# A change to a kernel

A Trainium2 kernel in Tile for eight cores. Each change is traced through the code before it is run; then its result is given, and at the end why.

## The inputs

From the reference program:

~~~python
kernel_name = 'mk_adj_resnorm_d2_adj_256_554312'
~~~

The reference program's inputs, by name, type and shape, before any split over the cores:

~~~text
x: bfloat16 [128, 128, 256]
adj: bfloat16 [128, 128, 128]
L0_gnn_W_t: bfloat16 [256, 256]
L0_gnn_b_t: bfloat16 [256]
L0_gnn_W_h: bfloat16 [256, 256]
L0_gnn_theta: bfloat16 [256, 256]
L1_gnn_w_se: bfloat16 [3, 256]
L1_gnn_b_se: bfloat16 [3]
L1_gnn_conv1_w: bfloat16 [256, 256, 1]
L1_gnn_bn1_g: bfloat16 [256]
L1_gnn_bn1_b: bfloat16 [256]
L1_gnn_bn1_m: bfloat16 [256]
L1_gnn_bn1_v: bfloat16 [256]
L1_gnn_conv2_w: bfloat16 [256, 256, 17]
L1_gnn_bn2_g: bfloat16 [256]
L1_gnn_bn2_b: bfloat16 [256]
L1_gnn_bn2_m: bfloat16 [256]
L1_gnn_bn2_v: bfloat16 [256]
L1_gnn_w_msg: bfloat16 [256, 256]
L1_gnn_b_msg: bfloat16 [256]
L1_gnn_w_ih: bfloat16 [768, 512]
L1_gnn_b_ih: bfloat16 [768]
L1_gnn_w_hh: bfloat16 [768, 256]
L1_gnn_b_hh: bfloat16 [768]
~~~

## The kernel

This version passes the check below. Parts that the changes do not touch are left out, as marked.

~~~python
from types import SimpleNamespace
import concourse.bass as bass
from concourse import mybir
from concourse.libnrt import PhysicalAddress, logical_to_physical_core_id
from concourse.masks import make_identity
from concourse.replica_groups import get_dma_mask_from_physical
BF = mybir.dt.bfloat16
F32 = mybir.dt.float32
ACT = mybir.ActivationFunctionType
ALU = mybir.AluOpType
AX = mybir.AxisListType
PSB = {"A": 3, "X": 1, "Y": 1, "Z": 1, "B": 2}
G = 4
NG = 4
DEL = 0.25
EPS = 1e-5
def input_shard_spec():
    ax = ("core_a", "core_b", "hbm")
    return {
        "x": (ax, None, None), "adj": (ax, None, None),
        "L1_gnn_conv2_w": (None, "hbm", None),
        "L1_gnn_w_ih": (ax, None), "L1_gnn_w_hh": (ax, None),
    }
def kernel(tc, ins, outs):
    nc = tc.nc
    V, S, P, T, SY = nc.vector, nc.scalar, nc.gpsimd, nc.tensor, nc.sync
    out = outs[0][:, :, :]
    I = {k: v[tuple(slice(None) for _ in v.shape)] for k, v in ins.items()}
    with (
        tc.sbuf_pool(name="const", bufs=1) as cp,
        tc.sbuf_pool(name="work", bufs=2) as wp,
        tc.sbuf_pool(name="small", bufs=3) as sp,
        tc.psum_pool(name="ps", bufs=1) as pp,
    ):
        def psf(name="pf", tag="A"):
            return pp.tile([128, 512], F32, tag=tag, name=name, bufs=PSB[tag])
        def psb(name="pb", tag="A"):
            return pp.tile([128, 1024], BF, tag=tag, name=name, bufs=PSB[tag])
        nat = tc.sbuf_pool(name="nat", bufs=1)
        np_ = nat.__enter__()
        RW = cp.tile([128, 8, 1088], BF, name="RW")
        SW = cp.tile([128, 8, 1280], BF, name="SW")
        W16 = cp.tile([128, 2, 256], BF, name="W16")
        GWr = np_.tile([128, 8, 576], BF, name="GWr")
        GW = cp.tile([128, 6, 768], BF, name="GW")
        land = [nc.dram_tensor(f"land{g}", [7, 128, G * 256], BF)[:, :, :] for g in range(NG - 1)]
        lands = [cp.tile([128, 7, 2, 256], BF, name=f"lands{h}") for h in range(2)]
        spid = S.partition_id()
        vpid = V.partition_id()
        xg, ag = [], []
        for g in range(NG):
            xg.append(cp.tile([128, G, 256], BF, name=f"x{g}"))
            ag.append(cp.tile([128, G, 128], BF, name=f"adj{g}"))
        def load_group(g, q=SY):
            q.dma_start(out=xg[g][:], in_=I["x"][g * G:(g + 1) * G].rearrange("b n d -> n b d"))
            q.dma_start(out=ag[g][:], in_=I["adj"][g * G:(g + 1) * G].rearrange("b n m -> n b m"))
        w2n = np_.tile([128, 2, 128 * 17], BF, name="w2n")
        thWh = cp.tile([128, 2, 512], BF, name="thWh")
        Wt = cp.tile([128, 2, 256], BF, name="Wt")
        gwn = np_.tile([96, 768], BF, name="gwn")
        w1n = np_.tile([128, 2, 256], BF, name="w1n")
        wmn = np_.tile([128, 2, 256], BF, name="wmn")
        wsn = np_.tile([128, 256], BF, name="wsn")
        btr = cp.tile([128, 256], BF, name="btr")
        ones0 = cp.tile([128, 128], BF, name="ones0")
        onec = cp.tile([128, 1], BF, name="onec")
        negdel = cp.tile([128, 1], BF, name="negdel")
        halfneg = cp.tile([128, 16], F32, name="halfneg")
        ident = cp.tile([128, 128], BF, name="ident")
        vec = {}
        def loadvec(q, nm, n):
            t = cp.tile([128, n], BF, name="v_" + nm)
            q.dma_start(out=t[:], in_=I["L1_gnn_" + nm].rearrange("(j p) -> p j", p=128))
            vec[nm] = t
        warm = cp.tile([128, 512], BF, name="warm")
        V.memset(warm[:], 0.0)
        V.memset(btr[:], 0.0)
        V.memset(onec[:], 1.0)
        V.memset(ones0[:], 0.0)
        V.memset(ones0[0:1, :], 1.0)
        V.memset(negdel[:], -DEL)
        bsr = cp.tile([128, 3], BF, name="bsr")
        V.memset(bsr[:], 0.0)
        mean = cp.tile([128, 128], BF, name="mean")
        V.memset(mean[:], -1.0 / 256)
        unit = cp.tile([128, 128], BF, name="unit")
        V.memset(unit[:], 0.0)
        V.memset(unit[0:1, :], 1.0 / (256 * DEL))
        posdel = cp.tile([128, 1], F32, name="posdel")
# ... lines 90 to 94 left out
        S.dma_start(out=ag[0][:], in_=I["adj"][0:G].rearrange("b n m -> n b m"))
        SY.dma_start(out=thWh[:, :, 0:256], in_=I["L0_gnn_theta"].rearrange("(k p) e -> p k e", p=128))
        S.dma_start(out=thWh[:, :, 256:512], in_=I["L0_gnn_W_h"].rearrange("(k p) e -> p k e", p=128))
# ... lines 98 to 107 left out
        SY.dma_start(out=w2n[:, 1], in_=I["L1_gnn_conv2_w"][128:256].rearrange("o c t -> o (c t)"))
        load_group(1)
        SY.dma_start(out=w1n[:], in_=I["L1_gnn_conv1_w"].rearrange("(j p) c t -> p j (c t)", p=128))
        SY.dma_start(out=gwn[:, 0:512], in_=I["L1_gnn_w_ih"][:, :])
# ... lines 112 to 114 left out
        loadvec(SY, "b_ih", 6)
        def rsqrt(dst, src, n):
            P.tensor_tensor(out=dst, in0=src, in1=halfneg[:, 0:n], op=ALU.pow)
        cc_ctx = tc.collective(replica_groups=[list(range(8))], shared_outs=[RW[:], SW[:], GWr[:], lands[0][:], lands[1][:]] + land, sems=4 + NG)
        cc = cc_ctx.__enter__()
        SL = "R p f -> S p R f"
        phs, Ut, UT1, UT2 = [], [], [], []
        for i in range(2):
            t = cp.tile([128, 2, G, 4, 38], BF, name=f"ph{i}")
            V.memset(t[:].rearrange("p k b f n -> p (k b f) n")[:, :, 0:2], 0.0)
            V.memset(t[:].rearrange("p k b f n -> p (k b f) n")[:, :, 34:38], 0.0)
            phs.append(t)
            t = cp.tile([128, G, 128], BF, name=f"Ut{i}")
            V.memset(t[:], 0.0)
            V.memset(t[:, :, 5:7], 1.0)
            V.memset(t[:, :, 35:37], 1.0)
            Ut.append(t)
            t = cp.tile([128, 512], BF, name=f"UT1{i}")
            V.memset(t[:], 0.0)
            UT1.append(t)
            t = cp.tile([128, 512], BF, name=f"UT2{i}")
            V.memset(t[:], 0.0)
            UT2.append(t)
        K = tc.keep_in_program_order
        w2r = np_.tile([128, 2, 5, 128], BF, name="w2r")
        why = "the index is below 8, so its half is below 4"
        vtap = nc.s_assert_within(vpid >> 1, 0, 3, skip_runtime_bounds_check_because=why) * 4
        scol = nc.s_assert_within(spid >> 1, 0, 3, skip_runtime_bounds_check_because=why) * 64
        def pick_taps(ob):
            wv = w2n[:].rearrange("p k (c t) -> p k t c", t=17)
            V.tensor_copy(out=w2r[:, ob, 0:4], in_=wv[:, ob, bass.ds(vtap, 4)])
            V.tensor_copy(out=w2r[:, ob, 4], in_=wv[:, ob, 16])
        def share_raw():
            rw = np_.tile([128, 1088], BF, name="rw")
            pt, p16 = psb("w2p"), psb("w16")
            for ob in range(2):
                for t in range(4):
                    T.transpose(pt[:, t * 256 + ob * 128:t * 256 + (ob + 1) * 128], w2r[:, ob, t], ident[:])
                T.transpose(p16[:, ob * 128:(ob + 1) * 128], w2r[:, ob, 4], ident[:])
            S.copy(out=rw[:, 0:1024], in_=pt[:])
            S.copy(out=rw[:, 1024:1088], in_=p16[:, bass.ds(scol, 64)])
            return cc.remote_dma_broadcast_einops(RW[:], rw[:], remote_sem=cc.sems[0], repeat=SL)
        def share_sums():
            sw = np_.tile([128, 1280], BF, name="sw")
            for i, qs in enumerate((((0, 2), (1, 3)), ((0, 1), (2, 3)), ((0, 1, 2, 3),))):
                pq = psf("sums", "XYZ"[i])
                for q, taps in enumerate(qs):
                    for ob in range(2):
                        for t in taps:
                            T.matmul(pq[:, q * 256 + ob * 128:q * 256 + (ob + 1) * 128], lhsT=w2r[:, ob, t], rhs=ident[:], start=t == taps[0], stop=t == taps[-1])
                n = len(qs) * 256
                S.copy(out=sw[:, i * 512:i * 512 + n], in_=pq[:, 0:n])
            cc.remote_dma_broadcast_einops(SW[:], sw[:], remote_sem=cc.sems[1], repeat=SL)
        def share_gru():
            pt = psb("gwp", "B")
            for k in range(6):
                K(T.transpose(pt[:, k * 96:(k + 1) * 96], gwn[:, k * 128:(k + 1) * 128], ident[0:96, 0:96]))
            gw = np_.tile([128, 576], BF, name="gw")
            K(S.copy(out=gw[:], in_=pt[:, 0:576]))
            cc.remote_dma_broadcast_einops(GWr[:], gw[:], remote_sem=cc.sems[2], repeat=SL)
        def share_wait(inc):
            cc.wait_inc(cc.sems[0], inc, acquire=[RW[:]], expected_ns=6500)
            cc.wait_inc(cc.sems[1], inc, acquire=[SW[:]], expected_ns=7000)
            cc.wait_inc(cc.sems[2], inc, acquire=[GWr[:]], expected_ns=7000)
        def merge_tap16():
            K(S.copy(out=W16[:].rearrange("p k (v o) -> p k v o", v=4),
                   in_=RW[:, :, 1024:1088].rearrange("p (v k) o -> p k v o", k=2)))
        def merge_weights():
            for k in range(6):
                K(V.tensor_copy(out=GW[:, k].rearrange("p (r o) -> p r o", r=8), in_=GWr[:, :, k * 96:(k + 1) * 96]))
        def rawW(t, kb, ob):
            if t == 16:
                return W16[:, kb, ob * 128:(ob + 1) * 128]
            o = (t % 4) * 256 + ob * 128
            return RW[:, (t // 4) * 2 + kb, o:o + 128]
        def sumW(q, v, kb, ob):
            if v == 4:
                return rawW(16, kb, ob)
            return SW[:, 2 * v + kb, q * 256 + ob * 128:q * 256 + (ob + 1) * 128]
        def gruW(k, j):
            return GW[:, k, j * 128:(j + 1) * 128]
        sc, bb = {}, {}
        b1 = cp.tile([128, 2], F32, name="b1")
        b2 = cp.tile([128, 2], F32, name="b2")
        w1T = cp.tile([128, 2, 256], BF, name="w1T")
        wmT = cp.tile([128, 2, 256], BF, name="wmT")
        wsT = cp.tile([128, 2, 128], BF, name="wsT")
        def bn_consts(k):
            ve = cp.tile([128, 2], F32, name="ve" + k)
            K(P.tensor_scalar(out=ve[:], in0=vec[f"bn{k}_v"][:], scalar1=EPS, scalar2=None, op0=ALU.add))
            rs = cp.tile([128, 2], F32, name="rs" + k)
            rsqrt(rs[:], ve[:], 2)
            sc[k] = cp.tile([128, 2], F32, name="sc" + k)
            P.tensor_tensor(out=sc[k][:], in0=rs[:], in1=vec[f"bn{k}_g"][:], op=ALU.mult)
            t1 = cp.tile([128, 2], F32, name="t1" + k)
            P.tensor_tensor(out=t1[:], in0=sc[k][:], in1=vec[f"bn{k}_m"][:], op=ALU.mult)
            bb[k] = cp.tile([128, 2], F32, name="bb" + k)
            P.tensor_tensor(out=bb[k][:], in0=vec[f"bn{k}_b"][:], in1=t1[:], op=ALU.subtract)
        def fold_biases():
            def fold_bias(w, bias_ap, n, e):
                npart = w.shape[0]
                sm = sp.tile([npart, n], F32, tag="fsm", name="fsm")
                be = sp.tile([npart, n], F32, tag="fbe", name="fbe")
                be2 = sp.tile([npart, n], F32, tag="fbe2", name="fbe2")
                e.tensor_reduce(out=sm[:], in_=w, axis=AX.X, op=ALU.add)
                e.tensor_scalar(out=be[:], in0=sm[:], scalar1=-DEL, scalar2=None, op0=ALU.mult)
                e.tensor_tensor(out=be2[:], in0=be[:], in1=bias_ap, op=ALU.add)
                for q in range(n):
                    e.tensor_scalar(out=be[:, q:q + 1], in0=be2[:, q:q + 1], scalar1=1.0 / (256 * DEL), scalar2=None, op0=ALU.mult)
                    e.tensor_scalar(out=w[:, q], in0=w[:, q], scalar1=be[:, q:q + 1], scalar2=None, op0=ALU.add)
            return lambda: fold_bias(wmn[:], vec["b_msg"][:], 2, V)
        def transposes(srcs, dst_flat, tag="B"):
            pt = psb("wtp", tag)
            for q, s_ in enumerate(srcs):
                T.transpose(pt[:, q * 128:(q + 1) * 128], s_, ident[:])
            S.copy(out=dst_flat, in_=pt[:, 0:len(srcs) * 128])
        def conv1_weights():
            transposes([w1n[:, ob, kb * 128:(kb + 1) * 128] for kb in range(2) for ob in range(2)],
                       w1T[:].rearrange("p k o -> p (k o)"))
            pw = psf("w1s", "Z")
            for ob in range(2):
                for kb in range(2):
                    T.matmul(pw[:, ob:ob + 1], lhsT=w1T[:, kb, ob * 128:(ob + 1) * 128], rhs=negdel[:], start=kb == 0, stop=kb == 1)
            return pw
        def conv1_bias(pw):
            V.tensor_tensor(out=b1[:], in0=pw[:, 0:2], in1=sc["1"][:], op=ALU.mult)
            V.tensor_tensor(out=b1[:], in0=b1[:], in1=bb["1"][:], op=ALU.add)
        def conv2_bias():
            bn_consts("2")
            P.tensor_scalar(out=b2[:], in0=bb["2"][:], scalar1=DEL, scalar2=None, op0=ALU.subtract)
        def msg_weights():
            transposes([wmn[:, ob, kb * 128:(kb + 1) * 128] for kb in range(2) for ob in range(2)],
                       wmT[:].rearrange("p k o -> p (k o)"))
            transposes([wsn[:, kb * 128:(kb + 1) * 128] for kb in range(2)], wsT[:].rearrange("p k o -> p (k o)"))
            pf = psf("fse", "X")
            for kb in range(2):
                T.matmul(pf[:, 0:3], lhsT=mean[:], rhs=wsT[:, kb, 0:3], start=kb == 0, stop=False)
            T.matmul(pf[:, 0:3], lhsT=unit[:], rhs=bsr[:], start=False, stop=True)
            return lambda: V.tensor_tensor(out=wsT[:, :, 0:3], in0=wsT[:, :, 0:3], in1=pf[:, 0:3].unsqueeze(1).broadcast_to([128, 2, 3]), op=ALU.add)
        brz = cp.tile([128, 4], F32, name="brz")
        bhn = cp.tile([128, 2], F32, name="bhn")
        hbhn = cp.tile([128, 2], F32, name="hbhn")
        bin_ = cp.tile([128, 2], F32, name="bin")
        def gru_bias():
            pw = psf("hhs", "B")
            for j in range(6):
                for kb in range(2):
                    T.matmul(pw[:, j:j + 1], lhsT=gruW(4 + kb, j), rhs=negdel[:], start=kb == 0, stop=kb == 1)
            bs_ = sp.tile([128, 6], F32, tag="bsum", name="bsum")
            V.tensor_tensor(out=bs_[:], in0=pw[:, 0:6], in1=vec["b_hh"][:], op=ALU.add)
            V.tensor_copy(out=bhn[:], in_=bs_[:, 4:6])
            V.tensor_scalar(out=hbhn[:], in0=bs_[:, 4:6], scalar1=0.5, scalar2=None, op0=ALU.mult)
            K(V.tensor_copy(out=bin_[:], in_=vec["b_ih"][:, 4:6]))
            V.tensor_tensor(out=brz[:], in0=bs_[:, 0:4], in1=vec["b_ih"][:, 0:4], op=ALU.add)
            V.tensor_scalar(out=brz[:], in0=brz[:], scalar1=0.5, scalar2=None, op0=ALU.mult)
        def norm_coeffs(mv, eps):
            rs = sp.tile([128, G], F32, tag="rs", name="rs")
            ve = sp.tile([128, G], F32, tag="ve", name="ve")
            V.tensor_scalar(out=ve[:], in0=mv[:, :, 1], scalar1=eps, scalar2=None, op0=ALU.add)
            rsqrt(rs[:], ve[:], G)
            nb = sp.tile([128, G], F32, tag="nb", name="nb")
            V.scalar_tensor_tensor(out=nb[:], in0=mv[:, :, 0], scalar=-1.0, in1=rs[:], op0=ALU.mult, op1=ALU.mult)
            return rs, nb
        def stageL0(g):
            start = g < 2
            x, a = xg[g], ag[g]
            fl = lambda t: t[:].rearrange("p b d -> p (b d)")
            xT = wp.tile([128, 2, 512], BF, tag="xT", name="xT")
            aT = wp.tile([128, 512], BF, tag="aT", name="aT", bufs=4)
            dege = sp.tile([128, G], F32, tag="dege", name="dege")
            nrm = sp.tile([128, G], F32, tag="nrm", name="nrm")
            fs = wp.tile([128, G, 256], BF, tag="fs", name="fs")
            het = wp.tile([128, G, 256], BF, tag="het", name="het")
            tg = wp.tile([128, G, 256], BF, tag="tg", name="tg")
            gate = wp.tile([128, G, 256], BF, tag="gate", name="gate")
            s1 = wp.tile([128, G, 256], BF, tag="s1", name="s1")
            h2 = lambda t, h: t[:, 2 * h:2 * h + 2].rearrange("p b d -> p (b d)")
            m = SimpleNamespace(x=x, aT=aT, het=het, gate=gate, s1=s1)
            def turn_x():
                pt = psb("xTp", "B")
                for kb in range(2):
                    for b in range(G):
                        T.transpose(pt[:, kb * 512 + b * 128:kb * 512 + (b + 1) * 128], x[:, b, kb * 128:(kb + 1) * 128], ident[:])
                S.copy(out=xT[:].rearrange("p k n -> p (k n)"), in_=pt[:])
            def turn_a():
                pt = psb("aTp", "B")
                for b in range(G):
                    T.transpose(pt[:, b * 128:(b + 1) * 128], a[:, b], ident[:])
                S.copy(out=aT[:], in_=pt[:, 0:512])
            def degrees():
                if g == 0:
                    deg = sp.tile([128, G], F32, tag="degs", name="degs")
                    V.tensor_reduce(out=deg[:], in_=a[:], axis=AX.X, op=ALU.add)
                    src = deg[:]
                else:
                    pdeg = psf("deg", "B")
                    for b in range(G):
                        T.matmul(pdeg[:, b:b + 1], lhsT=aT[:, b * 128:(b + 1) * 128], rhs=onec[:], start=True, stop=True)
                    src = pdeg[:, 0:G]
                V.tensor_scalar(out=dege[:], in0=src, scalar1=1e-6, scalar2=None, op0=ALU.add)
            def norms():
                rsqrt(nrm[:], dege[:], G)
            def theta_wh(b, het_on_v=False):
                pf = psf("fh")
                for kb in range(2):
                    T.matmul(pf[:], lhsT=xT[:, kb, b * 128:(b + 1) * 128], rhs=thWh[:, kb], start=kb == 0, stop=kb == 1)
                S.activation(out=fs[:, b], in_=pf[:, 0:256], func=ACT.Copy, scale=nrm[:, b:b + 1])
                if het_on_v:
                    V.tensor_copy(out=het[:, b], in_=pf[:, 256:512])
                else:
                    S.copy(out=het[:, b], in_=pf[:, 256:512])
            def gates(h):
                pg = psf("gate", "XY"[h] if start else "A")
                for q in range(2):
                    b = 2 * h + q
                    dst = pg[:, q * 256:(q + 1) * 256]
                    for kb in range(2):
                        T.matmul(dst, lhsT=xT[:, kb, b * 128:(b + 1) * 128], rhs=Wt[:, kb], start=kb == 0, stop=False)
                    T.matmul(dst, lhsT=ones0[:], rhs=btr[:], start=False, stop=True)
                S.activation(out=h2(tg, h), in_=pg[:], func=ACT.Tanh, scale=0.5)
            def gate_half(h):
                V.tensor_scalar(out=h2(gate, h), in0=h2(tg, h), scalar1=0.5, scalar2=0.5, op0=ALU.mult, op1=ALU.add)
            def fhom(h):
                ph = psf("fhom", "Z" if start and h == 0 else "A")
                for q in range(2):
                    b = 2 * h + q
                    T.matmul(ph[:, q * 256:(q + 1) * 256], lhsT=aT[:, b * 128:(b + 1) * 128], rhs=fs[:, b], start=True, stop=True)
                return ph
            def mix(h, ph, qs=(0, 1)):
                for q in qs:
                    b = 2 * h + q
                    V.scalar_tensor_tensor(out=s1[:, b], in0=ph[:, q * 256:(q + 1) * 256], scalar=nrm[:, b:b + 1], in1=het[:, b], op0=ALU.mult, op1=ALU.subtract)
            def front():
                turn_x()
                turn_a()
                degrees()
                norms()
                for b in range(G):
                    theta_wh(b)
                gates(0)
                gates(1)
                V.tensor_scalar(out=fl(gate), in0=fl(tg), scalar1=0.5, scalar2=0.5, op0=ALU.mult, op1=ALU.add)
                for h in range(2):
                    mix(h, fhom(h))
            m.turn_x, m.turn_a, m.degrees, m.norms, m.theta_wh, m.gates, m.gate_half = turn_x, turn_a, degrees, norms, theta_wh, gates, gate_half
            m.fhom, m.mix, m.front = fhom, mix, front
            return m
        def stageL0b(g, m):
            x, aT, het, gate, s1 = m.x, m.aT, m.het, m.gate, m.s1
            h2 = lambda t, h: t[:, 2 * h:2 * h + 2].rearrange("p b d -> p (b d)")
            u1 = wp.tile([128, G, 256], BF, tag="tg", name="u1")
            o = wp.tile([128, G, 256], BF, tag="o", name="o")
            om = wp.tile([128, G, 256], BF, tag="gate", name="om")
            ee = wp.tile([128, G, 256], BF, tag="het", name="ee")
            rl = wp.tile([128, G, 256], BF, tag="s1", name="rl")
            qq = wp.tile([128, G, 256], BF, tag="tg", name="qq")
            yy = wp.tile([128, G, 256], BF, tag="fs", name="yy")
            x1 = wp.tile([128, G, 256], BF, tag="x1", name="x1")
            mv = sp.tile([128, G, 2], F32, tag="mv", name="mv")
            rs = sp.tile([128, G], F32, tag="rs", name="rs")
            x1T = wp.tile([128, 2, 512], BF, tag="x1T", name="x1T", bufs=4)
            n = SimpleNamespace()
            def elu_a(h):
                V.tensor_tensor(out=h2(u1, h), in0=h2(gate, h), in1=h2(s1, h), op=ALU.mult)
            def elu_b(h):
                V.tensor_tensor(out=h2(o, h), in0=h2(u1, h), in1=h2(het, h), op=ALU.add)
            def elu_c(h):
                V.tensor_scalar(out=h2(om, h), in0=h2(o, h), scalar1=0.0, scalar2=None, op0=ALU.min)
                S.activation(out=h2(ee, h), in_=h2(om, h), func=ACT.Exp)
                V.tensor_scalar(out=h2(rl, h), in0=h2(o, h), scalar1=0.0, scalar2=None, op0=ALU.max)
            def elu(h):
                elu_a(h)
                elu_b(h)
                elu_c(h)
            def residual(h, eng=P):
                eng.tensor_tensor(out=h2(qq, h), in0=h2(rl, h), in1=h2(x, h), op=ALU.add)
            def stats(h):
                V.tensor_tensor(out=h2(yy, h), in0=h2(ee, h), in1=h2(qq, h), op=ALU.add)
                sts = [sp.tile([128, 6], F32, tag="st", name="st") for _ in range(2)]
                for q in range(2):
                    V.bn_stats(out=sts[q][:], in_=yy[:, 2 * h + q])
                for q in range(2):
                    V.bn_aggr(out=mv[:, 2 * h + q], in_=sts[q][:])
                ve = sp.tile([128, 2], F32, tag="ve", name="ve")
                V.tensor_scalar(out=ve[:], in0=mv[:, 2 * h:2 * h + 2, 1], scalar1=EPS, scalar2=None, op0=ALU.add)
                return ve
            def rstd(h, ve):
                rsqrt(rs[:, 2 * h:2 * h + 2], ve[:], 2)
            def apply(h):
                for q in range(2):
                    b = 2 * h + q
                    V.tensor_scalar(out=x1[:, b], in0=yy[:, b], scalar1=mv[:, b, 0:1], scalar2=rs[:, b:b + 1], op0=ALU.subtract, op1=ALU.mult)
            pt = []
            def turn(h):
                if not pt:
                    pt.append(psb("x1Tp", "B" if g < 2 else "A"))
                for kb in range(2):
                    for b in (2 * h, 2 * h + 1):
                        T.transpose(pt[0][:, kb * 512 + b * 128:kb * 512 + (b + 1) * 128], x1[:, b, kb * 128:(kb + 1) * 128], ident[:])
            def out_half(h):
                S.activation(out=x1T[:, :, h * 256:(h + 1) * 256], in_=pt[0][:].rearrange("p (k n) -> p k n", k=2)[:, :, h * 256:(h + 1) * 256],
                             func=ACT.Identity, bias=posdel[:])
            def back():
                for h in range(2):
                    elu(h)
                    residual(h)
                    rstd(h, stats(h))
                    apply(h)
                for h in range(2):
                    turn(h)
                S.activation(out=x1T[:].rearrange("p k n -> p (k n)"), in_=pt[0][:], func=ACT.Identity, bias=posdel[:])
                return x1T, aT
            n.elu_a, n.elu_b, n.elu_c = elu_a, elu_b, elu_c
            n.elu, n.residual, n.stats, n.rstd, n.apply, n.turn, n.out_half, n.back, n.res = elu, residual, stats, rstd, apply, turn, out_half, back, (x1T, aT)
            return n
        def stageL1(g, x1T, aT):
            ph = phs[g % 2]
            pv = ph[:].rearrange("p k b f n -> p (k b) f n")
            U = Ut[g % 2]
            U1, U2 = UT1[g % 2], UT2[g % 2]
            LV = wp.tile([128, 8, 8, 36], BF, tag="LV", name="LV")
            Ae = wp.tile([128, 512], BF, tag="Ae", name="Ae")
            A = wp.tile([128, 512], BF, tag="A", name="A")
            msg = wp.tile([128, G, 256], BF, tag="msg", name="msg")
            xnT = wp.tile([128, 2, 512], BF, tag="xnT", name="xnT", bufs=3)
            D1 = wp.tile([128, 8, 38], BF, tag="D1", name="D1")
            D3 = wp.tile([128, 8, 38], BF, tag="D3", name="D3")
            m = SimpleNamespace(res=(ph, LV, x1T, xnT))
            def conv1():
                for ob in range(2):
                    pc = psf("c1")
                    for kb in range(2):
                        T.matmul(pc[:], lhsT=w1T[:, kb, ob * 128:(ob + 1) * 128], rhs=x1T[:, kb], start=kb == 0, stop=kb == 1)
                    S.activation(out=ph[:, ob, :, :, 2:34].rearrange("p b f k -> p b k f"), in_=pc[:].rearrange("p (b k f) -> p b k f", b=G, f=4),
                                 func=ACT.Relu, bias=b1[:, ob:ob + 1], scale=sc["1"][:, ob:ob + 1])
# ... lines 450 to 462 left out
            def coords():
                ps_ = psf("s")
                for b in range(G):
                    for kb in range(2):
                        T.matmul(ps_[:, b * 4:b * 4 + 3], lhsT=x1T[:, kb, b * 128:(b + 1) * 128], rhs=wsT[:, kb, 0:3], start=kb == 0, stop=kb == 1)
                V.tensor_copy(out=U[:, :, 0:3], in_=ps_[:, 0:16].rearrange("p (b k) -> p b k", k=4)[:, :, 0:3])
                P.tensor_scalar(out=U[:, :, 32:35], in0=U[:, :, 0:3], scalar1=2.0, scalar2=None, op0=ALU.mult)
                sq3 = sp.tile([128, G, 3], F32, tag="sq3", name="sq3")
                P.tensor_tensor(out=sq3[:], in0=U[:, :, 0:3], in1=U[:, :, 0:3], op=ALU.mult)
                nsq = sp.tile([128, G], F32, tag="nsq", name="nsq")
# ... lines 473 to 476 left out
            def turn_u():
                pt = psb("Up")
                for b in range(G):
                    T.transpose(pt[:, b * 128:(b + 1) * 128], U[:, b], ident[:])
                S.copy(out=U1[0:7, :], in_=pt[0:7, 0:512])
                S.copy(out=U2[0:7, :], in_=pt[32:39, 0:512])
            def dist():
                pd = psf("dist")
                for b in range(G):
                    bs = slice(b * 128, (b + 1) * 128)
                    T.matmul(pd[:, bs], lhsT=U1[:, bs], rhs=U2[:, bs], start=True, stop=True)
                S.activation(out=Ae[:], in_=pd[:], func=ACT.Exp)
                V.tensor_tensor(out=A[:], in0=Ae[:], in1=aT[:], op=ALU.mult)
            def messages():
                for h in range(2):
                    pm = psf("msg")
                    for q in range(2):
                        b = 2 * h + q
                        for kb in range(2):
                            T.matmul(pm[:, q * 256:(q + 1) * 256], lhsT=x1T[:, kb, b * 128:(b + 1) * 128], rhs=wmT[:, kb], start=kb == 0, stop=kb == 1)
                    S.activation(out=msg[:, 2 * h:2 * h + 2].rearrange("p b d -> p (b d)"), in_=pm[:], func=ACT.Relu)
            def gather():
                for ob in range(2):
                    pn = psf("nmp")
                    for b in range(G):
                        bs = slice(b * 128, (b + 1) * 128)
                        T.matmul(pn[:, bs], lhsT=msg[:, b, ob * 128:(ob + 1) * 128], rhs=A[:, bs], start=True, stop=True)
                    S.copy(out=xnT[:, ob], in_=pn[:])
            def all_():
                conv1()
                sequences()
                coords()
                turn_u()
                dist()
                messages()
                gather()
                return m.res
            m.conv1, m.sequences, m.coords, m.turn_u, m.dist, m.messages, m.gather, m.all = conv1, sequences, coords, turn_u, dist, messages, gather, all_
            return m
        def stageB(g, ph, LV, x1T, xnT):
            pv = ph[:].rearrange("p k b f n -> p (k b) f n")
            seq = {q: LV[:, q] for q in range(8)}
            seq[8] = pv[:, :, 3, 0:36]
            raw = lambda j, n: [(lambda kb, ob, t=4 * v + j: rawW(t, kb, ob)) for v in range(n)]
            sm = lambda q, n: [(lambda kb, ob, v=v: sumW(q, v, kb, ob)) for v in range(n)]
            def product(dst, taps, s_, ob):
                n = 2 * len(taps)
                i = 0
                for v, w in enumerate(taps):
                    for kb in range(2):
                        T.matmul(dst.rearrange("p (b r) -> p b r", b=G), lhsT=w(kb, ob), rhs=seq[s_][:, kb * G:(kb + 1) * G, v:v + 32],
                                 start=i == 0, stop=i == n - 1)
                        i += 1
            xcT = wb.tile([128, 2, 512], BF, tag="xcT", name="xcT")
            for ob in range(2):
                s2, bo = sc["2"][:, ob:ob + 1], b2[:, ob:ob + 1]
                X, Y, Z = psf("X", "X"), psf("Y", "Y"), psf("Z", "Z")
                qs = lambda t, q: t[:, q * 128:(q + 1) * 128]
                if g == 0:
                    product(qs(X, 0), raw(0, 5), 0, ob)
                    product(qs(X, 1), raw(1, 4), 5, ob)
                    product(qs(X, 2), raw(2, 4), 2, ob)
                    product(qs(X, 3), raw(3, 4), 7, ob)
                product(qs(Z, 0), sm(4, 5), 8, ob)
                product(qs(Y, 0), sm(0, 5), 1, ob)
                product(qs(Y, 1), sm(1, 4), 6, ob)
                product(qs(Y, 2), sm(2, 5), 3, ob)
                product(qs(Y, 3), sm(3, 4), 4, ob)
                Zs = wb.tile([128, 128], F32, tag="Zs", name="Zs")
                S.activation(out=Zs[:], in_=Z[:, 0:128], func=ACT.Identity, scale=s2, bias=bo)
                M = wb.tile([128, 2, 128], BF, tag="M", name="M")
                S.activation(out=M[:].rearrange("p c n -> p (c n)"), in_=Y[:, 256:512], func=ACT.Copy, scale=s2)
                Gs = wb.tile([128, 2, 128], BF, tag="Gs", name="Gs")
                V.scalar_tensor_tensor(out=Gs[:], in0=Y[:, 0:256].rearrange("p (a n) -> p a n", a=2), scalar=s2,
                                       in1=Zs[:].unsqueeze(1).broadcast_to([128, 2, 128]), op0=ALU.mult, op1=ALU.add)
                H = wb.tile([128, 2, 2, 128], BF, tag="H", name="H")
                V.tensor_tensor(out=H[:], in0=Gs[:].unsqueeze(1).broadcast_to([128, 2, 2, 128]),
                                in1=M[:].unsqueeze(2).broadcast_to([128, 2, 2, 128]), op=ALU.add)
                H2 = wb.tile([128, 4, G, 32], BF, tag="H2", name="H2")
                (P if g < NG - 1 else V).tensor_tensor(out=H2[:], in0=H[:].rearrange("p c a (b r) -> p (c a) b r", b=G),
                                in1=x1T[:, ob].rearrange("p (b r f) -> p f b r", b=G, f=4), op=ALU.add)
                if g:
                    product(qs(X, 0), raw(0, 5), 0, ob)
                    product(qs(X, 1), raw(1, 4), 5, ob)
                    product(qs(X, 2), raw(2, 4), 2, ob)
                    product(qs(X, 3), raw(3, 4), 7, ob)
                Rr = wb.tile([128, 512], BF, tag="Rr", name="Rr")
                V.scalar_tensor_tensor(out=Rr[:], in0=X[:], scalar=s2, in1=H2[:].rearrange("p f b r -> p (f b r)"), op0=ALU.mult, op1=ALU.add)
                S.activation(out=xcT[:, ob].rearrange("p (b r f) -> p f b r", b=G, f=4), in_=Rr[:].rearrange("p (f b r) -> p f b r", f=4, b=G), func=ACT.Relu)
            if g == NG - 1:
                last_gru(g, x1T, xnT, xcT)
                return
            trz = wb.tile([128, 4, 512], BF, tag="trz", name="trz", bufs=1)
            kxs = [(2, xnT, 0), (3, xnT, 1), (4, x1T, 0), (5, x1T, 1), (0, xcT, 0), (1, xcT, 1)]
            for ob in range(4):
                pr = psf("rz", "B")
                for i, (k, m, mk) in enumerate(kxs):
                    T.matmul(pr[:], lhsT=gruW(k, ob), rhs=m[:, mk], start=i == 0, stop=i == 5)
                S.activation(out=trz[:, ob], in_=pr[:], func=ACT.Tanh, scale=0.5, bias=brz[:, ob:ob + 1])
            rz = wb.tile([128, 4, 512], BF, tag="rzg", name="rzg")
            for q in range(2):
                V.tensor_scalar(out=rz[:, 2 * q:2 * q + 2], in0=trz[:, 2 * q:2 * q + 2], scalar1=0.5 - 0.25 * q, scalar2=0.5 + 0.25 * q, op0=ALU.mult, op1=ALU.add)
            y2 = wb.tile([128, 2, 512], BF, tag="y2", name="y2")
            for ob in range(2):
                pgh = psf("ghn", "B")
                for kb in range(2):
                    T.matmul(pgh[:], lhsT=gruW(4 + kb, 4 + ob), rhs=x1T[:, kb], start=kb == 0, stop=kb == 1)
                pgi = psf("gin", "B")
                ki = [(2, xnT, 0), (3, xnT, 1), (0, xcT, 0), (1, xcT, 1)]
                for i, (k, m, mk) in enumerate(ki):
                    T.matmul(pgi[:], lhsT=gruW(k, 4 + ob), rhs=m[:, mk], start=i == 0, stop=i == 3)
                u = wb.tile([128, 512], BF, tag="gu", name="gu")
                V.scalar_tensor_tensor(out=u[:], in0=pgh[:], scalar=bhn[:, ob:ob + 1], in1=rz[:, ob], op0=ALU.add, op1=ALU.mult)
                v = wb.tile([128, 512], BF, tag="gv", name="gv")
                V.tensor_tensor(out=v[:], in0=pgi[:], in1=u[:], op=ALU.add)
                n_ = wb.tile([128, 512], BF, tag="gn", name="gn")
                S.activation(out=n_[:], in_=v[:], func=ACT.Tanh, bias=bin_[:, ob:ob + 1])
                nD = wb.tile([128, 512], BF, tag="gu", name="nD")
                V.tensor_scalar(out=nD[:], in0=n_[:], scalar1=DEL, scalar2=None, op0=ALU.add)
                d_ = wb.tile([128, 512], BF, tag="gd", name="gd")
                V.tensor_tensor(out=d_[:], in0=x1T[:, ob], in1=nD[:], op=ALU.subtract)
                p_ = wb.tile([128, 512], BF, tag="gv", name="gp")
                P.tensor_tensor(out=p_[:], in0=rz[:, 2 + ob], in1=d_[:], op=ALU.mult)
# ... lines 600 to 604 left out
            mv = sp.tile([128, G, 2], F32, tag="mv", name="mv")
            for b in range(G):
                st = sp.tile([128, 6], F32, tag="st", name="st")
# ... lines 608 to 610 left out
            ot = wb.tile([128, G * 256], BF, tag="ot", name="ot")
# ... lines 612 to 632 left out
        def last_gru(g, x1T, xnT, xcT):
            kxs = [(4, x1T, 0), (5, x1T, 1), (2, xnT, 0), (3, xnT, 1), (0, xcT, 0), (1, xcT, 1)]
            kgi = [(2, xnT, 0), (3, xnT, 1), (0, xcT, 0), (1, xcT, 1)]
            kgh = [(4, x1T, 0), (5, x1T, 1)]
            tags = (dict(R="A", Z="A", GH="B", GI="B"), dict(R="A", Z="X", GH="Z", GI="B"))
            obs = lambda ob: slice(ob * 256, (ob + 1) * 256)
            x1m = wb.tile([128, 2, 512], BF, tag="trz", name="x1m", bufs=1)
            V.tensor_scalar(out=x1m[:], in0=x1T[:], scalar1=DEL, scalar2=None, op0=ALU.subtract)
            for h in range(2):
                hs = slice(h * 256, (h + 1) * 256)
                def acc(tag, j0, ks):
                    p = psf("g" + tag, tags[h][tag])
                    for ob in range(2):
                        for i, (k, m, mk) in enumerate(ks):
                            T.matmul(p[:, obs(ob)], lhsT=gruW(k, j0 + ob), rhs=m[:, mk, hs], start=i == 0, stop=i == len(ks) - 1)
                    return p
                pgh = acc("GH", 4, kgh)
                pr = acc("R", 0, kxs)
                pgi = acc("GI", 4, kgi)
                pz = acc("Z", 2, kxs)
                t_ = wb.tile([128, 2, 512], BF, tag="rzg", name="lt")
                rz = wb.tile([128, 512], BF, tag="Rr", name="lrz")
                ghb = wb.tile([128, 512], BF, tag="H", name="lgh")
                n_ = wb.tile([128, 512], BF, tag="gn", name="ln")
                u = wb.tile([128, 512], BF, tag="gu", name="lu")
                v = wb.tile([128, 512], BF, tag="gv", name="lv")
                d_ = wb.tile([128, 2, 256], BF, tag="gd", name="ld")
                p_ = wb.tile([128, 512], BF, tag="gv", name="lp")
                y2 = wb.tile([128, 2, 256], BF, tag="y2", name="ly")
# ... lines 662 to 676 left out
                mv = sp.tile([128, 2, 2], F32, tag="lmv", name="lmv")
                for b in range(2):
                    for kb in range(2):
                        T.transpose(py[:, b * 256 + kb * 128:b * 256 + (kb + 1) * 128], y2[:, kb, b * 128:(b + 1) * 128], ident[:])
                    st = sp.tile([128, 6], F32, tag="st", name="st")
                    V.bn_stats(out=st[:], in_=py[:, b * 256:(b + 1) * 256])
                    V.bn_aggr(out=mv[:, b], in_=st[:])
                ve = sp.tile([128, 2], F32, tag="lve", name="lve")
                V.tensor_scalar(out=ve[:], in0=mv[:, :, 1], scalar1=0.25 * EPS, scalar2=None, op0=ALU.add)
                rs = sp.tile([128, 2], F32, tag="lrs", name="lrs")
                rsqrt(rs[:], ve[:], 2)
                ot = wb.tile([128, 2, 256], BF, tag="lot", name="lot")
# ... lines 689 to 696 left out
        with tc.manual_schedule(engines={et.PE, et.Activation, et.DVE, et.Pool}):
            pw = psf("warm", "Z")
            for _ in range(6):
                T.matmul(pw[:], lhsT=warm[:, 0:128], rhs=warm[:], start=True, stop=True)
            f0, f1 = stageL0(0), stageL0(1)
            fold_msg = fold_biases()
            f0.turn_x()
            f0.degrees()
            f0.norms()
            bn_consts("1")
            f0.turn_a()
            fold_msg()
            f0.theta_wh(0, True)
# ... lines 710 to 714 left out
            f0.gates(1)
            p0 = f0.fhom(0)
            p1 = f0.fhom(1)
            k0 = stageL0b(0, f0)
            f0.gate_half(0)
            f0.mix(0, p0)
            pick_taps(1)
            inc = share_raw()
            f1.turn_x()
            k0.elu_a(0)
            f0.gate_half(1)
            k0.elu_b(0)
            f0.mix(1, p1, (0,))
            k0.elu_c(0)
            k0.residual(0)
            f0.mix(1, p1, (1,))
            k0.elu_a(1)
            f1.turn_a()
            share_sums()
            k0.elu_b(1)
            k0.elu_c(1)
            f1.degrees()
            f1.norms()
            v0 = k0.stats(0)
            k0.rstd(0, v0)
            k0.residual(1, V)
            pw = conv1_weights()
            load_group(2, S)
            share_gru()
            share_wait(inc)
            load_group(3, S)
            fold_se = msg_weights()
            v1 = k0.stats(1)
            k0.rstd(1, v1)
            conv2_bias()
            f1.theta_wh(0)
            f1.theta_wh(1)
            k0.apply(0)
            k0.turn(0)
            k0.out_half(0)
            conv1_bias(pw)
            f1.theta_wh(2)
            q0 = f1.fhom(0)
            k0.apply(1)
            k0.turn(1)
            k0.out_half(1)
            fold_se()
            f1.theta_wh(3)
            f1.mix(0, q0)
            f1.gates(0)
            f1.gate_half(0)
            l0 = stageL1(0, *k0.res)
            k1 = stageL0b(1, f1)
            k1.elu_a(0)
            l0.conv1()
            merge_tap16()
            l0.coords()
            q1 = f1.fhom(1)
            f1.gates(1)
            k1.elu_b(0)
            k1.elu_c(0)
            l0.sequences()
            k1.residual(0)
            l0.turn_u()
            f1.mix(1, q1)
            l0.messages()
            f1.gate_half(1)
            k1.elu_a(1)
            l0.dist()
            k1.elu_b(1)
            k1.elu_c(1)
            k1.residual(1)
            l0.gather()
            b[0] = l0.res
            v0 = k1.stats(0)
            k1.rstd(0, v0)
            v1 = k1.stats(1)
            k1.rstd(1, v1)
            k1.apply(0)
            k1.turn(0)
            k1.out_half(0)
            k1.apply(1)
            k1.turn(1)
            k1.out_half(1)
            merge_weights()
        a = {1: k1.res}
        a[2] = stageL0(2)
        a[2].front()
        gru_bias()
        nat.__exit__(None, None, None)
        wbp = tc.sbuf_pool(name="workb", bufs=2)
        wb = wbp.__enter__()
        for g in range(NG):
            if g + 1 < NG:
                b[g + 1] = stageL1(g + 1, *a.pop(g + 1)).all()
            if g + 3 < NG:
                a[g + 3] = stageL0(g + 3)
                a[g + 3].front()
            if g + 2 < NG:
                a[g + 2] = stageL0b(g + 2, a[g + 2]).back()
            stageB(g, *b.pop(g))
        cc_ctx.__exit__(None, None, None)
        wbp.__exit__(None, None, None)
~~~

## The check

Each version is built for the chip and then run in the instruction-level simulator with its race detector on. The run must end, and the outputs must be finite and agree with the reference within bounds. A version can fail by a data race, a semaphore race, a deadlock, NaN or inf, wrong values, a read of memory that it has not written, or a refusal by the build. The simulator fills memory that was never written with NaN and refuses most reads of bytes that still belong to an earlier tile. Tile gives a tile its slot at its first write; tiles of one tag take their slots in the order in which the code first writes them, while other ready work may be reordered; a deadlock over slots is found when the kernel is built. The race detector takes semaphore waits and drains, with what follows from them, as order. Queue order serves between TensorE's matmuls and transposes, except in the row-tile case below; on another engine it does not order a compute instruction's write after an earlier compute instruction's read, whatever the distance. It also counts as data races, when nothing orders them, two engines on one PSUM bank and 32-partition quadrant, reads included; two matmuls from different row tiles of one tiling mode into one bank and quadrant; and two Pool instructions in which different Q7 cores both read or both write the same 16 partitions, the cores being counted from each operand's start partition. A wait on an engine's compute instruction covers its earlier compute instructions. Most reads of SBUF or PSUM bytes last written under another tensor's name are refused, padding included.

## Change 1, to the kernel above

~~~diff
--- before.py
+++ after.py
@@ -41,7 +41,6 @@
         RW = cp.tile([128, 8, 1088], BF, name="RW")
         SW = cp.tile([128, 8, 1280], BF, name="SW")
         W16 = cp.tile([128, 2, 256], BF, name="W16")
-        GWr = np_.tile([128, 8, 576], BF, name="GWr")
         GW = cp.tile([128, 6, 768], BF, name="GW")
         land = [nc.dram_tensor(f"land{g}", [7, 128, G * 256], BF)[:, :, :] for g in range(NG - 1)]
         lands = [cp.tile([128, 7, 2, 256], BF, name=f"lands{h}") for h in range(2)]
@@ -61,6 +60,11 @@
         w1n = np_.tile([128, 2, 256], BF, name="w1n")
         wmn = np_.tile([128, 2, 256], BF, name="wmn")
         wsn = np_.tile([128, 256], BF, name="wsn")
+        w2r = np_.tile([128, 2, 5, 128], BF, name="w2r")
+        rw = np_.tile([128, 1088], BF, name="rw")
+        sw = np_.tile([128, 1280], BF, name="sw")
+        gw = np_.tile([128, 576], BF, name="gw")
+        GWr = np_.tile([128, 8, 576], BF, name="GWr")
         btr = cp.tile([128, 256], BF, name="btr")
         ones0 = cp.tile([128, 128], BF, name="ones0")
         onec = cp.tile([128, 1], BF, name="onec")
@@ -136,7 +140,6 @@
             V.memset(t[:], 0.0)
             UT2.append(t)
         K = tc.keep_in_program_order
-        w2r = np_.tile([128, 2, 5, 128], BF, name="w2r")
         why = "the index is below 8, so its half is below 4"
         vtap = nc.s_assert_within(vpid >> 1, 0, 3, skip_runtime_bounds_check_because=why) * 4
         scol = nc.s_assert_within(spid >> 1, 0, 3, skip_runtime_bounds_check_because=why) * 64
@@ -145,7 +148,6 @@
             V.tensor_copy(out=w2r[:, ob, 0:4], in_=wv[:, ob, bass.ds(vtap, 4)])
             V.tensor_copy(out=w2r[:, ob, 4], in_=wv[:, ob, 16])
         def share_raw():
-            rw = np_.tile([128, 1088], BF, name="rw")
             pt, p16 = psb("w2p"), psb("w16")
             for ob in range(2):
                 for t in range(4):
@@ -155,7 +157,6 @@
             S.copy(out=rw[:, 1024:1088], in_=p16[:, bass.ds(scol, 64)])
             return cc.remote_dma_broadcast_einops(RW[:], rw[:], remote_sem=cc.sems[0], repeat=SL)
         def share_sums():
-            sw = np_.tile([128, 1280], BF, name="sw")
             for i, qs in enumerate((((0, 2), (1, 3)), ((0, 1), (2, 3)), ((0, 1, 2, 3),))):
                 pq = psf("sums", "XYZ"[i])
                 for q, taps in enumerate(qs):
@@ -169,7 +170,6 @@
             pt = psb("gwp", "B")
             for k in range(6):
                 K(T.transpose(pt[:, k * 96:(k + 1) * 96], gwn[:, k * 128:(k + 1) * 128], ident[0:96, 0:96]))
-            gw = np_.tile([128, 576], BF, name="gw")
             K(S.copy(out=gw[:], in_=pt[:, 0:576]))
             cc.remote_dma_broadcast_einops(GWr[:], gw[:], remote_sem=cc.sems[2], repeat=SL)
         def share_wait(inc):
@@ -347,6 +347,8 @@
             def front():
                 turn_x()
                 turn_a()
+                front2()
+            def front2():
                 degrees()
                 norms()
                 for b in range(G):
@@ -357,7 +359,7 @@
                 for h in range(2):
                     mix(h, fhom(h))
             m.turn_x, m.turn_a, m.degrees, m.norms, m.theta_wh, m.gates, m.gate_half = turn_x, turn_a, degrees, norms, theta_wh, gates, gate_half
-            m.fhom, m.mix, m.front = fhom, mix, front
+            m.fhom, m.mix, m.front, m.front2 = fhom, mix, front, front2
             return m
         def stageL0b(g, m):
             x, aT, het, gate, s1 = m.x, m.aT, m.het, m.gate, m.s1
@@ -528,11 +530,11 @@
                                  start=i == 0, stop=i == n - 1)
                         i += 1
             xcT = wb.tile([128, 2, 512], BF, tag="xcT", name="xcT")
-            for ob in range(2):
+            def conv2(ob):
                 s2, bo = sc["2"][:, ob:ob + 1], b2[:, ob:ob + 1]
                 X, Y, Z = psf("X", "X"), psf("Y", "Y"), psf("Z", "Z")
                 qs = lambda t, q: t[:, q * 128:(q + 1) * 128]
-                if g == 0:
+                if g == 0 and ob == 0:
                     product(qs(X, 0), raw(0, 5), 0, ob)
                     product(qs(X, 1), raw(1, 4), 5, ob)
                     product(qs(X, 2), raw(2, 4), 2, ob)
@@ -555,7 +557,7 @@
                 H2 = wb.tile([128, 4, G, 32], BF, tag="H2", name="H2")
                 (P if g < NG - 1 else V).tensor_tensor(out=H2[:], in0=H[:].rearrange("p c a (b r) -> p (c a) b r", b=G),
                                 in1=x1T[:, ob].rearrange("p (b r f) -> p f b r", b=G, f=4), op=ALU.add)
-                if g:
+                if g or ob:
                     product(qs(X, 0), raw(0, 5), 0, ob)
                     product(qs(X, 1), raw(1, 4), 5, ob)
                     product(qs(X, 2), raw(2, 4), 2, ob)
@@ -563,6 +565,9 @@
                 Rr = wb.tile([128, 512], BF, tag="Rr", name="Rr")
                 V.scalar_tensor_tensor(out=Rr[:], in0=X[:], scalar=s2, in1=H2[:].rearrange("p f b r -> p (f b r)"), op0=ALU.mult, op1=ALU.add)
                 S.activation(out=xcT[:, ob].rearrange("p (b r f) -> p f b r", b=G, f=4), in_=Rr[:].rearrange("p (f b r) -> p f b r", f=4, b=G), func=ACT.Relu)
+            conv2.xcT = xcT
+            return conv2
+        def stageG(g, x1T, xnT, xcT):
             if g == NG - 1:
                 last_gru(g, x1T, xnT, xcT)
                 return
@@ -739,9 +744,9 @@
             k0.rstd(0, v0)
             k0.residual(1, V)
             pw = conv1_weights()
-            load_group(2, S)
             share_gru()
             share_wait(inc)
+            load_group(2, S)
             load_group(3, S)
             fold_se = msg_weights()
             v1 = k0.stats(1)
@@ -786,24 +791,29 @@
             k1.residual(1)
             l0.gather()
             b[0] = l0.res
+            merge_weights()
+            nat.__exit__(None, None, None)
+            wbp = tc.sbuf_pool(name="workb", bufs=2)
+            wb = wbp.__enter__()
+            conv = stageB(0, *b[0])
             v0 = k1.stats(0)
             k1.rstd(0, v0)
             v1 = k1.stats(1)
             k1.rstd(1, v1)
+            conv(0)
+            a = {2: stageL0(2)}
+            a[2].turn_x()
             k1.apply(0)
             k1.turn(0)
             k1.out_half(0)
             k1.apply(1)
+            a[2].turn_a()
+            conv(1)
             k1.turn(1)
             k1.out_half(1)
-            merge_weights()
-        a = {1: k1.res}
-        a[2] = stageL0(2)
-        a[2].front()
+        a[1] = k1.res
+        a[2].front2()
         gru_bias()
-        nat.__exit__(None, None, None)
-        wbp = tc.sbuf_pool(name="workb", bufs=2)
-        wb = wbp.__enter__()
         for g in range(NG):
             if g + 1 < NG:
                 b[g + 1] = stageL1(g + 1, *a.pop(g + 1)).all()
@@ -812,6 +822,10 @@
                 a[g + 3].front()
             if g + 2 < NG:
                 a[g + 2] = stageL0b(g + 2, a[g + 2]).back()
-            stageB(g, *b.pop(g))
+            if g:
+                conv = stageB(g, *b[g])
+                conv(0)
+                conv(1)
+            stageG(g, *b.pop(g)[2:], conv.xcT)
         cc_ctx.__exit__(None, None, None)
         wbp.__exit__(None, None, None)
~~~

### Trace

1. The hunks, in the diff's order.
 - `GWr` moves from early in pool `nat` to the end of its tiles. `w2r`, `rw`, `sw`, `gw` move from their points of use to the same place.
 - `front` is split into `turn_x`, `turn_a` and a new `front2`, which is exported on `m`.
 - The `ob` loop of `stageB` becomes a function `conv2(ob)`; the early X products run only for `g == 0 and ob == 0`. The function carries `xcT` as an attribute.
 - The rest of `stageB` becomes `stageG(g, x1T, xnT, xcT)`.
 - `load_group(2, S)` moves behind `share_wait(inc)`.
 - In the manual schedule, `merge_weights()` moves up, `nat` closes and `workb` opens there, and `conv(0)`, `a[2].turn_x()`, `a[2].turn_a()`, `conv(1)` are woven among the steps of `k1`. PSUM tags X, Y, Z, B are touched.
 - The final loop runs `stageB` for g = 1 to 3 and `stageG` for all g.

2. Pool `nat`. The same tiles exist before and after, bufs=1 each: `GWr` 9216 bytes, `w2n` 8704, `gwn` 1536, `w1n` 1024, `wmn` 1024, `wsn` 512, `w2r` 2560, `rw` 2176, `sw` 2560, `gw` 1152. The sum is 30464 bytes either way. `workb` opens at the same nesting depth and gets no new tag. Space does not grow. Is `GWr` still defined before `shared_outs=[RW[:], SW[:], GWr[:], ...`? Yes, its line stands well above that call.

3. Are the moved source tiles fully written before they are sent? `rw` gets columns 0:1024 and 1024:1088 of 1088. `sw` gets i=0 at 0:512, i=1 at 512:1024, i=2 at 1024:1280. `gw` gets 0:576 of 576. All are written under their own names, and each function runs once, so one allocation serves.

4. Does any access to a `nat` tile come after the new `nat.__exit__`? `w2n` and `w2r` end with `pick_taps`, `share_raw`, `share_sums`; `gwn` and `gw` with `share_gru`; `w1n` with `conv1_weights`; `wmn` and `wsn` with `msg_weights`. `GWr` is last read in `merge_weights`, which now precedes the exit. `gru_bias`, which runs later, reads `GW`, `negdel` and `vec`, all from `cp`. No printed line touches `nat` later.

5. Can a peer's broadcast land in `GWr` after `workb` has taken those bytes? `cc.wait_inc(cc.sems[2], inc, acquire=[GWr[:]], ...)` stands before `merge_weights`, and the V copies of `merge_weights` read the acquired tile. A `workb` tile over those bytes must follow these reads. There is one broadcast into `GWr` per core, so nothing arrives later. The outgoing DMAs that read `rw`, `sw`, `gw` are accessors of those tiles, and a tile's release depends on all its accessors. The first `workb` writes now come sooner, which can cost a wait, not an overlap.

6. Operands of `conv(0)` at its new place. `LV` and `phs[0]` come from `l0.conv1` and `l0.sequences`; `RW` and `SW` are acquired in `share_wait`; `W16` is filled by `merge_tap16`; `sc["2"]` and `b2` by `conv2_bias`; `x1T` by both `k0.out_half` calls. Each line precedes `conv = stageB(0, *b[0])`. `phs[0]` is next rewritten by `stageL1(2)`, in the loop's g=1 trip, after `conv(1)`.

7. PSUM tags X, Y, Z have one slot each. The question is whether `conv(0)` can wait on a tile whose last reader is issued later.
 - X: the last printed holder is `fse`, read by `fold_se()`, which is earlier.
 - Z: `w1s` is read by `conv1_bias(pw)`, earlier.
 - Y: `sums` is copied in `share_sums`; `f1.gates` uses A because `start` is g < 2 and so may use X and Y, each read by its own Tanh at once.
 In fact g=1 gives `start` true, so `f1.gates(0)` takes X and `f1.gates(1)` takes Y, and `f1.fhom(0)` takes Z, read by `f1.mix(0, q0)`. All are before `conv(0)`.
 Then `conv(1)`: Z and Y products come first on TensorE and wait for the Zs, M and Gs readers of `conv(0)`; X waits for its Rr reader. These are all issued earlier. No cycle.

8. Step 7 first assigned `f1.gates` to A, and its own next sentence put that right: A applies only from g=2 on.

9. Tag B, two slots. `a[2].turn_x` takes one and its `S.copy` follows at once. `k1.turn(0)` opens `x1Tp` and holds it until `out_half(1)`. Meanwhile `a[2].turn_a` needs the other slot, whose holder `xTp` was released by a copy issued earlier. `conv(1)` uses no B. `k1.turn(1)` continues in the open tile. At most two B tiles live at once, so it fits.

10. Work tags in the manual part. `xT` (2 slots): the third tile reuses that of `f0`, whose printed readers are done. `aT` (4 slots): this is the third. `x1` of `k1` is first written at `apply(0)`; the readers of `k0.x1` are the `k0.turn` transposes, earlier. The `fs`, `tg`, `het`, `gate`, `s1` tiles of `a[2]` are first written in `front2`, after every step of `k1`, though their `tile()` calls come sooner. A slot is taken at the first write, so the order is that of the writes.

11. `workb` tags for two calls: `Zs`, `M`, `Gs`, `H`, `H2`, `Rr` have two slots each, one per `ob`. `xcT(0)` stays live until `stageG(0)`; `xcT(1)` takes the second slot, and `xcT(2)` follows `stageG(0)`. That closes.

12. Moved load. `load_group(2, S)` writes `xg[2]` and `ag[2]` for the first time; `a[2].turn_x` and `turn_a` come much later and carry the dependency on the DMA. `f0` and `f1` use groups 0 and 1 only.

13. Names and arguments. `b.pop(g)[2:]` of `(ph, LV, x1T, xnT)` is `(x1T, xnT)`, and `conv.xcT` is the fourth argument of `stageG`. At g=0 the loop keeps the `conv` from the manual part; at g=1, 2, 3 it is rebound before use. `a[1] = k1.res` is set before `a.pop(1)`; `a[2]` is an unfinished `stageL0` that `front2` completes before `stageL0b(2, ...)`. `wb` is bound before `stageB` runs. The printed parts of `stageG` use no name local to `stageB` besides `xcT`; parts of it are left out, so the verdict rests on the printed ones.

14. Values. At g=0, ob=1, the X products merely move behind Y. Each `product` opens with `start=i == 0` on its own 128 columns and completes before the next one begins. The Trainium skill's PSUM page says that a `first_mm` matmul clears only bits, over the bank's written quadrants, and harms a group still open there. No group is open here, so finished columns keep their data.

15. Engines: `H2` on Pool reads `H` and `x1T`, both SBUF. PSUM operands go only to `S` and `V`. No new operand form appears.

16. Weighing. The riskiest new access is the first writing of `workb` tiles inside the manual part, over bytes of pool `nat`. It closes with the `wait_inc` on `cc.sems[2]`, the reads in `merge_weights`, and the release of each tile after all accessors. The remaining doubt is closing and opening pools inside `manual_schedule`, a builder matter that no printed line shows to be refused. A slot deadlock would be next in rank, but every wait traced points backwards in issue order. The forecast is a pass.

Verdict before the run: it passes the check (chance of passing: 78 in 100).

### Result

The version passed the check.

## Why change 1 passed

A near version deadlocked:

~~~text
concourse.bass_interp.DeadlockException: Deadlock detected!
Core 0, ins I-693, BassTilePoolBoundary (release boundary of pool nat) from kernel.py::794 deadlocked waiting for instruction I-954, InstTensorCopy from kernel.py::184 to complete in instruction I-693
Core 0, ins I-693, BassTilePoolBoundary (release boundary of pool nat) from kernel.py::794 deadlocked waiting for instruction I-955, InstTensorCopy from kernel.py::184 to complete in instruction I-693
Core 0, ins I-694, BassTilePoolBoundary (alloc boundary of pool workb) from kernel.py::796 deadlocked waiting for instruction I-693, BassTilePoolBoundary (release boundary of pool nat) from kernel.py::794 to complete in instruction I-694
[cut]
~~~

From that version to this one:

~~~diff
--- before.py
+++ after.py
@@ -745,7 +745,7 @@
             k0.residual(1, V)
             pw = conv1_weights()
-            load_group(2, S)
             share_gru()
             share_wait(inc)
+            load_group(2, S)
             load_group(3, S)
             fold_se = msg_weights()
@@ -792,4 +792,5 @@
             l0.gather()
             b[0] = l0.res
+            merge_weights()
             nat.__exit__(None, None, None)
             wbp = tc.sbuf_pool(name="workb", bufs=2)
@@ -811,5 +812,4 @@
             k1.turn(1)
             k1.out_half(1)
-            merge_weights()
         a[1] = k1.res
         a[2].front2()
~~~

The riskiest move is closing `nat` and opening `workb` inside the manual schedule. `nat.__exit__` puts a release boundary into the order, and that boundary waits for every access to a `nat` tile. `GWr` lives in `nat`, and `merge_weights()` is its only printed reader. Change 1 calls `merge_weights()` directly before `nat.__exit__(None, None, None)`, so every awaited access is already issued when the boundary comes.

The near version called `merge_weights()` only after `k1.out_half(1)`, behind the exit. Its message shows the release boundary of `nat`, I-693, waiting for I-954 and I-955, `InstTensorCopy` from line 184. Counted from the hunk headers, line 184 is the `V.tensor_copy` in `merge_weights`, and line 794 is `nat.__exit__`. The alloc boundary of `workb`, I-694, waited for I-693. In that version `conv(0)` and `conv(1)` stood between the exit and the copies, and their V instructions write `workb` tiles. The copies are wrapped in `K`, which is `tc.keep_in_program_order`, and the schedule lists `et.DVE`, so they stayed behind that work. That work needed `workb`, `workb` needed the release of `nat`, and the release needed the copies. The other differing line, `load_group(2, S)`, writes tiles of `cp`, and no message line shown names it.

The rule, from the message and the code: a pool's release boundary waits for all accesses to its tiles, so in a fixed order they must not stand behind work that needs a pool waiting for that release. Before change 1 the exit stood after the schedule block, behind `merge_weights()`. A deadlock found by the build gives no program, so nothing reaches a chip.

The trace in hindsight. The forecast was right. Step 4 decided it: `GWr` is "last read in `merge_weights`, which now precedes the exit". Step 5 added that peers' writes are acquired before those reads.

Step 7 is false where it says "X: the last printed holder is `fse`", since `f1.gates(0)` holds X later, and in "`f1.gates` uses A". Its first lines on Z and Y name true readers of `w1s` and `sums`, but these are not the last holders: `f1.fhom(0)` holds Z later and `f1.gates(1)` holds Y. Step 7 itself goes on to the right holders, and step 8 withdraws A. The recounted sum of 30464 bytes in step 2 stands.

The pass settles step 16's doubt about pools inside `manual_schedule`. Steps 6 and 13 rested partly on left-out lines.

To carry over. When a pool's exit moves earlier inside a manual schedule, check that every access to its tiles, merges of received data included, is issued before that exit; one left behind it can make the release boundary deadlock.
